# A change to a kernel

A Trainium2 kernel in raw Bass. Each change is traced through the code before it is run; then its result is given, and at the end why.

## The kernel

This version passes the check below. Parts that the changes do not touch are left out, as marked.

~~~python
from contextlib import ExitStack
import numpy as np
import concourse.bass as bass
from concourse import mybir
ALU = mybir.AluOpType
ACT = mybir.ActivationFunctionType
AX = mybir.AxisListType
F32 = mybir.dt.float32
BF16 = mybir.dt.bfloat16
F16 = mybir.dt.float16
I32 = mybir.dt.int32
I16 = mybir.dt.int16
# ... lines 13 to 24 left out
class Steps:
# ... lines 26 to 29 left out
    def leave(self, times):
        assert self.n - self.start == self.per, (self.n - self.start, self.per)
        self.n = self.start + self.per * times
        self.i = None
# ... lines 34 to 43 left out
def two_layers_kernel(nc, x, itok, ctxT, ctxO, mask, w_redT, wgT, W1, b1, W2, b2,
                      WqT, bq, WkT, bk, WvT, bv, bvc, WoT, bo, gate_w, up_w, down_w, s_in, s_in_down, out):
    NT, D = x.shape
    NB, S = ctxT.shape[1], ctxT.shape[3]
# ... lines 48 to 52 left out
    NTILE = NT // P
# ... lines 54 to 68 left out
    HD = D // NH
# ... lines 70 to 75 left out
    NXT = NTILE + 5
# ... lines 77 to 80 left out
    with es:
# ... lines 82 to 94 left out
        before = sb("before", [P, P])
# ... lines 96 to 103 left out
        epsc = sb("epsc", [P, 1])
        tscr = sb("tscr", [P, 1])
# ... lines 106 to 205 left out
        X2 = sb("X2", [P, NXT, D], F32, ec)
        st2 = sb("st2", [P, NXT, 6], F32, ec)
        mv2 = sb("mv2", [P, NXT, 2], F32, ec)
        sd2 = sb("sd2", [P, NXT], F32, ec)
        rs2 = sb("rs2", [P, NXT], F32, ec)
        nm2 = sb("nm2", [P, NXT], F32, ec)
# ... lines 212 to 274 left out
        s_v, s_p = sem("s_v"), sem("s_p")
# ... lines 276 to 291 left out
        s_cx = [sem(f"s_cx{k}") for k in range(NTILE // 4)]
        s_cst, s_csd = sem("s_cst"), sem("s_csd")
# ... lines 294 to 305 left out
        s_dst, s_dsd, s_xq, s_xqT, s_xqe, s_gm, s_um, s_sil, s_hq, s_hT, s_hTe, s_dn, s_y = [
            sem(n) for n in ("s_dst", "s_dsd", "s_xq", "s_xqT", "s_xqe", "s_gm", "s_um", "s_sil", "s_hq", "s_hT", "s_hTe",
                             "s_dn", "s_y")]
        s_h, s_gs, s_nm2, s_x4 = sem("s_h"), sem("s_gs"), sem("s_nm2"), sem("s_x4")
# ... lines 310 to 316 left out
        def _(sp):
# ... lines 318 to 362 left out
            with sp.Fori(0, NG2 // 2 - 1) as i:
# ... lines 364 to 372 left out
            for t in range(0, NTILE, 4):
# ... lines 374 to 378 left out
            with sp.Fori(0, NTILE // 4) as i:
# ... lines 380 to 383 left out
            for k in range(2):
                sp.wait_ge(s_out[k], 16 * (NTILE // 4) + 16)
        @block.gpsimd
        def _(pool):
# ... lines 388 to 401 left out
            pool.memset(epsc[:], EPS)
            pool.memset(tscr[:], 1.0)
# ... lines 404 to 442 left out
            with pool.Fori(0, NG2 // 2) as i:
# ... lines 444 to 453 left out
            pool.memset(mv2[:], 0.0)
            pool.memset(X2[:, 0:1, :], 0.0)
            pool.memset(X2[:, NTILE + 1:NXT, :], 0.0).then_inc(s_kbz, 1)
            pool.wait_ge(s_flag, 1)
            narrow = pool.value_load(flag[0:1, 0:1], min_val=0, max_val=1)
            with pool.If(narrow == 1):
# ... lines 460 to 466 left out
                def batch(b, p=None):
                    if p is not None:
                        pool.wait_ge(n_kv, p)
                        context(b + 3)
# ... lines 471 to 473 left out
                with pool.Fori(0, NB // 2 - 2) as i:
                    batch(i * 2 + 1, p=i + 2)
            with pool.Else():
                pool.sem_inc(s_cv, 1)
                with pool.Fori(0, NB) as b:
                    pool.wait_ge(s_cv, b + 1)
                    pool.tensor_copy(cb[:], ctxs[:, bass.ds(b, 1), :, 0:S].rearrange("p o c s -> p (o c) s")).then_inc(s_cb, 1)
                pool.wait_ge(s_cv, NB + 1)
            pool.wait_ge(s_wmx, 1)
            pool.partition_all_reduce(gmx[:, 3:6], gmx[:, 0:3], P, bass.bass_isa.ReduceOp.max).then_inc(s_war, 1)
            pool.drain().then_inc(s_cdone, 1)
        @block.scalar
        def _(act):
            act.wait_ge(s_const, N_CONST)
            act.activation(tscr[:], epsc[:], ACT.Sqrt)
            act.wait_ge(s_pe0, 2)
            act.activation(rnorm[:, 0, :], bank[7][:, 0:E2], ACT.Sqrt).then_inc(s_sq0, 1)
            act.wait_ge(s_gw, 1)
            for c in range(DC):
                ins = act.copy(ctxs[:, 0:NB, c, S:S + E2], gwp[:, c, 0:E2].unsqueeze(1).broadcast_to([P, NB, E2]))
            ins.then_inc(s_gwc, 1)
            for b in range(2):
                act.wait_ge(s_ge1, b + 1)
                act.copy(gexT[:, b, :], bank[4 + b]).then_inc(s_get, 1)
            def evacuate(g):
                for p in range(count1(g) // 2):
                    act.wait_ge(s_t, g * 2 + (p + 1))
                    for z in range(2):
                        ins = act.copy(xz[g % 2][:, 2 * p:2 * p + 2, z, :, z * PU:(z + 1) * PU],
                                       bank[p][:].rearrange("p (u c t) -> p u c t", u=2, c=DC)[..., z * PU:(z + 1) * PU])
                    ins.then_inc(s_xt, 1)
            def deviations(g, k):
                act.wait_ge(s_st[k], g + 1)
                var = row[g % 3][:, :, C_MR + 1] if k else mv[:, g % 3, :, 1]
                act.activation(var, var, ACT.Sqrt, bias=epsc[:, 0:1]).then_inc(s_sd[k], 1)
            def normalised(g):
                act.wait_ge(s_nmr, g + 1)
                for u in range(count1(g)):
                    ins = act.activation(xn0[:, u, :], xg[g % NXG][:, u, :], ACT.Identity, bias=nmr[:, g % 2, u:u + 1],
                                         scale=rs[:, g % 2, u:u + 1])
                    if u % 2:
                        ins.then_inc(s_xn, 1)
            deviations(0, 0)
            normalised(0)
            deviations(1, 0)
            evacuate(0)
            normalised(1)
            for g in range(NG):
                if g + 1 < NG:
                    evacuate(g + 1)
                if g + 2 < NG:
                    deviations(g + 2, 0)
                    normalised(g + 2)
                deviations(g, 1)
            act.wait_ge(s_ziv, 1)
            for e in range(1, E2, 2):
                r = act.value_load(zi[0:1, e:e + 1], min_val=0, max_val=E2 * R2)
                act.dma_start(rows_d[bass.ds(r, P), :], zeros[:]).then_inc(s_zd, 16)
            act.activation(tscr[:], tscr[:], ACT.Gelu)
            def scores_rows(g, h):
                act.wait_ge(s_dl, g + 1)
                act.activation(th[:], dl[:], ACT.Tanh, scale=0.5).then_inc(s_th, 1)
                for p in range(2):
                    act.wait_ge(s_tb, g * 2 + (p + 1))
                    act.copy(xt[h][:, 2 * p:2 * p + 2].rearrange("p u c t -> p (u c t)"), bank[p][:]).then_inc(s_xtb, 1)
            scores_rows(0, 0)
            with act.Fori(0, NG2 // 2) as i:
                for h in range(2):
                    g = i * 2 + h
                    def gelu(u):
                        act.wait_ge(s_hb, g * 4 + (u + 1))
                        act.activation(hid[:, u, :], hid[:, u, :], ACT.Gelu).then_inc(s_ge, 1)
                    def hidden_out(u):
                        act.wait_ge(s_ht, g * 4 + (u + 1))
                        act.copy(hidT[:, u % 2].rearrange("p c t -> p (c t)"), bank[4 + u % 2][:]).then_inc(s_hte, 1)
                    gelu(0)
                    gelu(1)
                    hidden_out(0)
                    gelu(2)
                    hidden_out(1)
                    gelu(3)
                    scores_rows(g + 1, 1 - h)
                    hidden_out(2)
                    hidden_out(3)
            act.wait_ge(s_x2, 4 * NG2)
# ... lines 559 to 568 stand in the diff
            act.wait_ge(s_flag, 1)
            narrow = act.value_load(flag[0:1, 0:1], min_val=0, max_val=1)
            with act.If(narrow == 1):
                def rows_norm(bt):
                    act.wait_ge(n_ct, bt)
                    for q in range(2):
                        t = bt * 2 + (q + 1)
                        act.activation(xn3[:, q, :], X2[:, bass.ds(t, 1), :].rearrange("p o d -> p (o d)"), ACT.Identity,
                                       bias=nm2[:, bass.ds(t, 1)], scale=rs2[:, bass.ds(t, 1)]).then_inc(n_xn, 1)
                def rows_out(bt):
                    act.wait_ge(n_ct, bt + 1)
                    act.copy(xt3[:].rearrange("p c s -> p (c s)"), bank[6][:]).then_inc(n_xt, 1)
                def queries_out(bt, h):
                    act.wait_ge(n_q, bt + 1)
                    for c in range(DC):
                        ins = act.activation(nQT[h][:, c, :], bank[6][:, c * S:(c + 1) * S], ACT.Identity,
                                             bias=bq4[:, c:c + 1], scale=HD ** -0.5)
                    ins.then_inc(n_qe, 1)
                def values_out(b, q):
                    act.wait_ge(n_cT, b * 2 + (q + 1))
                    act.copy(ctxoT[:].rearrange("p c q -> p (c q)"), bank[0][:, 0:DC * P]).then_inc(n_cTe, 1)
                def exps(b, q):
                    for k in range(2):
                        act.wait_ge(n_sub, b * 4 + (2 * q + k + 1))
                        half = nS[q][:, HG * k:HG * k + HG, :]
                        ins = act.activation(half, half, ACT.Exp)
                    ins.then_inc(n_exp, 1)
                def probs_out(b, q):
                    act.wait_ge(n_pT, b * 2 + (q + 1))
                    act.copy(nPT[q][:], turned).then_inc(n_pTe, 1)
                def keys_out(p):
                    act.wait_ge(n_kv, p + 1)
                    act.wait_ge(n_kb, p * 2)
                    for c in range(DC):
                        ins = act.activation(nK[:, c], bank[1][:, c * 2 * KW:(c + 1) * 2 * KW].rearrange("p (b s) -> p b s", b=2),
                                             ACT.Identity, bias=bkS[:, c:c + 1])
                    ins.then_inc(n_kc, 1)
                def context_out(b, h, first=False):
                    if not first:
                        act.wait_ge(n_pv, b * 2 - 2)
                    V4 = bank[1][KW * h:KW * h + KW, D:2 * D].rearrange("p (n t w) -> p n t w", t=2, w=HD)
                    for t in range(2):
                        ins = act.copy(nVB[h][KW * t:KW * t + KW, :, VW * t:VW * t + HD], V4[:, :, t, :])
                    ins.then_inc(n_va, 1)
                def batch(b, h, first=False, second=False, p=None, last=False, end=False):
                    if not first:
                        probs_out(b - 1, 1)
                        values_out(b - 1, 0)
                    if not last and not end:
                        queries_out(b + 1, 1 - h)
                        if b is not NB - 2:
                            rows_norm(b + 2)
                    if not end:
                        exps(b, 0)
                    if not last and not end:
                        context_out(b + 1, 1 - h, first=first)
                    if not first:
                        values_out(b - 1, 1)
                    if not end:
                        probs_out(b, 0)
                    if not last and not end and b is not NB - 2:
                        rows_out(b + 2)
                    if p is not None:
                        keys_out(p)
                    if not end:
                        exps(b, 1)
                act.wait_ge(s_nm2, 1)
                rows_norm(0)
                act.wait_ge(n_kv, 1)
                for c in range(DC):
                    ins = act.activation(nK[:, c], bank[1][:, c * 2 * KW:(c + 1) * 2 * KW].rearrange("p (b s) -> p b s", b=2),
                                         ACT.Identity, bias=bkS[:, c:c + 1])
                ins.then_inc(n_kc, 1)
                rows_out(0)
                queries_out(0, 0)
                act.wait_ge(s_kbz, 3)
# ... lines 645 to 663 stand in the diff
                    for c in range(DC):
                        act.wait_ge(s_cq, b * DC + (c + 1))
                        act.activation(QT[:, c, :], bank[1 + c % 2][:, 0:S], ACT.Identity, bias=bq4[:, c:c + 1],
                                       scale=HD ** -0.5).then_inc(s_cqe, 1)
                    for j in range(2 * NC4):
                        act.wait_ge(s_sub, b * 8 + (j + 1))
                        act.activation(sm[:, j % 2], sm[:, j % 2], ACT.Exp).then_inc(s_exp, 1)
                        act.wait_ge(s_pT, b * 8 + (j + 1))
                        for k in range(2):
                            ins = act.copy(pt[:, 4 * k:4 * k + 4, :].rearrange("p k q -> p (k q)"), bank[5 + k][:])
                        ins.then_inc(s_pTe, 1)
                        if j % NC4 == NC4 - 1:
                            act.wait_ge(s_cT, b * 2 + (j // NC4 + 1))
                            act.copy(ctxoT[:].rearrange("p c q -> p (c q)"), bank[0][:, 0:DC * P]).then_inc(s_cTe, 1)
                act.wait_ge(s_fin, 2 * NB)
            act.drain().then_inc(s_cdone, 1)
            act.wait_ge(s_dst, 1)
            act.activation(sd2[:], mv2[:, :, 1], ACT.Sqrt, bias=epsc[:, 0:1]).then_inc(s_dsd, 1)
            act.activation(tscr[:], tscr[:], ACT.Silu)
            def rows_norm(g):
                for u in range(4):
                    t = g * 4 + (u + 1)
                    ins = act.activation(x4[:, u, :], X2[:, bass.ds(t, 1), :].rearrange("p o d -> p (o d)"), ACT.Identity,
                                         bias=nm2[:, bass.ds(t, 1)], scale=rs2[:, bass.ds(t, 1)])
                ins.then_inc(s_x4, 1)
                act.wait_ge(s_x4, g + 1)
                act.activation(absx, top(x4[:].rearrange("p u d -> p (u d)")), ACT.Abs).then_inc(s_ax, 1)
# ... lines 691 to 697 stand in the diff
                    act.wait_ge(s_wT, 2 * n + k + 1)
                    ins = act.copy((gT, uT)[n][:, :, k * 512:(k + 1) * 512],
                                   bank[k][:].bitcast(BF16).rearrange("p (c o) -> p c o", c=DC))
                    ins.then_inc(s_wTe, 1)
            def x_out(g):
                act.wait_ge(s_xqT, g + 1)
                act.copy(xqT[:].rearrange("p u c t -> p (u c t)"), bank[0][:].bitcast(BF16)).then_inc(s_xqe, 1)
            def silu(t, u, first=False):
                for k in range(2):
                    act.wait_ge(s_gm, 2 * t + (k + 1))
                    if not first:
                        act.wait_ge(s_h, 2 * t + (k - 3))
                    act.activation(sil[:, u % 2, k * 512:(k + 1) * 512], bank[2 + k][:], ACT.Silu,
                                   scale=gmx[:, 8:9]).then_inc(s_sil, 1)
            def hidden_size(t, u):
                act.wait_ge(s_h, 2 * t + 2)
                act.activation(absh[:, u * FF:(u + 1) * FF], top(hh[u // 2][:, (u % 2) * FF:(u % 2 + 1) * FF]),
                               ACT.Abs).then_inc(s_ah, 1)
            def hidden_half(g, p):
                act.wait_ge(s_vh, g * 2 + (p + 1))
                act.mul(hf[p][:], top(wraw[:, p, :]), ABOVE).then_inc(s_fh, 1)
            act.wait_ge(s_gs, 1)
            rows_half(0)
            x_out(0)
            rows_norm(1)
            for u in range(4):
                silu(u, u, first=u < 2)
                if u:
                    hidden_size(u - 1, u - 1)
            hidden_size(3, 3)
            for t in range(DC):
                act.wait_ge(s_wT, 4 + t + 1)
                act.copy(dT[:, :, t * P:(t + 1) * P], bank[t][:].bitcast(BF16)
                         .rearrange("p (c o) -> p c o", c=FT)).then_inc(s_wTe, 1)
            def hidden_out(g, u):
                act.wait_ge(s_hT, g * 4 + (u + 1))
                act.copy(hqT[:, u % 2].rearrange("p c t -> p (c t)"), bank[(6, 0, 6, 6)[u]][:].bitcast(BF16)).then_inc(s_hTe, 1)
            def group(i, first=False, last=False):
                t = i * 4 + 4
                rows_half(i + 1)
                if not first:
                    hidden_out(i - 1, 2)
                hidden_half(i, 0)
                if not first:
                    hidden_out(i - 1, 3)
                x_out(i + 1)
                hidden_half(i, 1)
                silu(t, 0)
                silu(t + 1, 1)
                hidden_size(t, 0)
                silu(t + 2, 2)
                hidden_size(t + 1, 1)
                silu(t + 3, 3)
                hidden_size(t + 2, 2)
                hidden_size(t + 3, 3)
                if not last:
                    rows_norm(i + 2)
                hidden_out(i, 0)
                hidden_out(i, 1)
            NGR = NTILE // 4
            group(0, first=True)
            with act.Fori(0, NGR - 3) as i:
                group(i + 1)
            group(NGR - 2, last=True)
            for p in range(2):
                hidden_out(NGR - 2, 2 + p)
                hidden_half(NGR - 1, p)
            for u in range(4):
                hidden_out(NGR - 1, u)
        @block.tensor
        def _(pe):
            pe.wait_ge(s_const, 2)
            pe.wait_ge(s_dv0, 1)
            pe.matmul(bank[0][:, 0:E1], before[:], ohs[:, 0, :], start=True, stop=True)
            pe.matmul(bank[0][:, E1:2 * E1], before[:], ohs[:, 1, :], start=True, stop=False)
            pe.matmul(bank[0][:, E1:2 * E1], ones[:], ohs[:, 0, :], start=False, stop=True)
            for c in range(2):
                ins = pe.matmul(bank[1][0:E1, 0:1], ohs[:, c, :], ones[:, 0:1], start=c == 0, stop=c == 1)
            ins.then_inc(s_pe0, 1)
            pe.wait_ge(s_cen, 1)
# ... lines 778 to 858 left out
            with pe.Fori(0, NG2 // 2) as i:
# ... lines 860 to 909 left out
            with pe.If(narrow == 1):
# ... lines 911 to 937 left out
                def score(b, h, q, first=False):
# ... lines 939 to 946 left out
                    for c in range(DC):
                        for k in range(4):
                            w = slice(32 * k, 32 * k + 32)
# ... lines 950 to 985 left out
                def batch(b, h, first=False, p=None, last=False, end=False):
                    if not first:
                        probs_in(b - 1, 1, last=end)
                        project_turn(b - 1, 0)
                    if not last and not end:
                        queries(b + 1)
                    if not first:
                        project(b - 1, 0)
                    if not end:
                        score(b, h, 1, first=first)
                    if not first:
                        weigh(b - 1, 1 - h, 1)
                    if not end:
                        probs_in(b, 0)
                    if not first:
                        project_turn(b - 1, 1)
                    if not last and not end and b is not NB - 2:
                        rows_in(b + 2)
                    if p is not None:
                        keys_values(p)
                    if not first:
                        project(b - 1, 1)
                    if not last and not end:
                        score(b + 1, 1 - h, 0)
                    if not end:
                        weigh(b, h, 0, first=first)
# ... lines 1012 to 1019 left out
                batch(0, 0, first=True, p=1)
                with pe.Fori(0, NB // 2 - 2) as i:
                    batch(i * 2 + 1, 1)
                    batch(i * 2 + 2, 0, p=i + 2)
                batch(NB - 3, 1)
                batch(NB - 2, 0)
                batch(NB - 1, 1, last=True)
                batch(NB, 0, end=True)
                pe.wait_ge(n_fin, 2 * NB + 1)
            with pe.Else():
                with pe.Fori(0, NB) as b:
# ... lines 1031 to 1170 left out
            NGR = NTILE // 4
# ... lines 1172 to 1174 left out
            with pe.Fori(0, NGR - 2) as k:
# ... lines 1176 to 1186 left out
        def _(v):
# ... lines 1188 to 1380 left out
                st.link(v.scalar_tensor_tensor(niF[:, 1, :], R[:, :, C_ID], -1.0, niF[:, 1, :], ALU.add, ALU.add))
                v.tensor_copy(niU[:, h, :], niF[:, 1, :])
                v.wait_ge(s_th, g + 1)
                ts(num[:], th[:], 1.0, None, ALU.add)
                st.link(ts(den[:], th[:], -1.0, 1.0, ALU.mult, ALU.add))
                st.link(v.reciprocal(den[:], den[:]))
                st.link(tt(num[:], num[:], den[:], ALU.mult))
                st.link(red(sco[:, 0, :], num[:], AX.X, ALU.add))
                st.link(v.reciprocal(sco[:, 1 + h, :], sco[:, 0, :]))
                v.sem_inc(s_idle, 1)
            next_rows(0, 0, 0)
            next_scores(0, 0)
            with v.Fori(0, NG2 // 2) as i:
                st.enter(i, 2 * 8)
                for h in range(2):
                    g = i * 2 + h
                    def context_size():
                        red(boundc[:, bass.ds(g, 1)], ctxs[:, bass.ds(i * 3 + 2 * h, 2), :, 0:S].rearrange("p b c s -> p (b c) s"),
                            AX.XY, ALU.max, apply_absolute_value=True)
                    def expert(u):
                        return v.value_load(b_exp[0:1, bass.ds(g * 4 + u, 1)], min_val=0, max_val=E2 - 1)
                    def hidden(u):
                        ex = expert(u)
                        v.wait_ge(s_h1, g * 4 + (u + 1))
                        tt(hid[:, u, :], bank[2 + u % 2][:], b1s[:, bass.ds(ex, 1), :].rearrange("p o s -> p (o s)"),
                           ALU.add).then_inc(s_hb, 1)
                    def outs(u):
                        ex = expert(u)
                        v.wait_ge(s_o, g * 4 + (u + 1))
                        tt(oT[:, u % 2, :], bank[6 + u % 2][:, 0:D], b2s[:, bass.ds(ex, 1), :].rearrange("p o s -> p (o s)"),
                           ALU.add).then_inc(s_ot, 1)
                        v.wait_ge(s_ot, g * 4 + (u + 1))
                        v.scalar_tensor_tensor(row[h][:, u, 0:D], oT[:, u % 2, :], sco[:, 1 + h, u:u + 1], row[h][:, u, 0:D],
                                               ALU.mult, ALU.add).then_inc(s_x2, 1)
                    hidden(0)
                    hidden(1)
                    hidden(2)
                    context_size()
                    outs(0)
                    next_rows(g + 1, 1 - h, i + h)
                    hidden(3)
                    next_scores(g + 1, 1 - h)
                    outs(1)
                    outs(2)
                    outs(3)
                st.leave(NG2 // 2)
            v.wait_ge(s_x2, 4 * NG2)
            red(bound[:, 2:3], boundc[:], AX.X, ALU.max).then_inc(s_bnd, 1)
            v.drain().then_inc(s_bdone, 1)
            v.wait_ge(s_bndT, 1)
            red(boundm[:], bank[6][0:8, 0:P], AX.X, ALU.max).then_inc(s_bnd, 1)
            v.wait_ge(s_bndT, 2)
            st.link(v.tensor_copy(boundA[:], bank[6][0:1, P:P + 8]))
            q1, k1, c1, bq1, bk1, m1, g1 = (boundA[0:1, n:n + 1] for n in range(7))
            st.link(v.scalar_tensor_tensor(mrow[0:1, 0, 0:1], q1, 512.0, bq1, ALU.mult, ALU.add))
            st.link(tt(mrow[0:1, 1, 0:1], c1, k1, ALU.mult))
            st.link(v.scalar_tensor_tensor(mrow[0:1, 1, 0:1], mrow[0:1, 1, 0:1], 256.0, bk1, ALU.mult, ALU.add))
            st.link(tt(mrow[0:1, 2, 0:1], mrow[0:1, 0, 0:1], mrow[0:1, 1, 0:1], ALU.mult))
            st.link(ts(mrow[0:1, 2, 0:1], mrow[0:1, 2, 0:1], float(HD) / 2, 400.0, ALU.mult, ALU.add))
            st.link(v.scalar_tensor_tensor(mrow[0:1, 0, 0:1], m1, 1.0e-6, g1, ALU.mult, ALU.add))
            st.link(tt(mrow[0:1, 2, 0:1], mrow[0:1, 2, 0:1], mrow[0:1, 0, 0:1], ALU.add))
            ts(flag[:], mrow[0:1, 2, 0:1], 0.0, None, ALU.is_lt).then_inc(s_flag, 1)
            v.wait_ge(s_flag, 1)
            narrow = v.value_load(flag[0:1, 0:1], min_val=0, max_val=1)
            def all_rows(done):
                v.sem_inc(s_idle, 1)
                for t in range(1, NTILE + 1):
                    ins = v.bn_aggr(mv2[:, t, :], st2[:, t, :])
                ins.then_inc(done, 1)
            v.wait_ge(s_bdone, 3)
            v.wait_ge(s_kbz, 1)
            def some_stats(k, steps):
                v.wait_ge(s_cx[k], 16)
                v.sem_inc(s_idle, 1)
                for t in range(1 + 4 * k, 5 + 4 * k):
                    ins = v.bn_stats(st2[:, t, :], X2[:, t, :])
                steps.link(ins)
                v.sem_inc(s_idle, 1)
                for t in range(1 + 4 * k, 5 + 4 * k):
                    ins = v.bn_aggr(mv2[:, t, :], st2[:, t, :])
# ... lines 1461 to 1467 stand in the diff
            def normed(out_, t):
                src = X2[:, bass.ds(t + 1, 1), :].rearrange("p o d -> p (o d)")
                if len(out_.shape) == 3:
                    src = src.rearrange("p (b k) -> p b k", k=BLOCK)
                return ts(out_, src,
                          mv2[:, bass.ds(t + 1, 1), 0:1].rearrange("p o d -> p (o d)"), rs2[:, bass.ds(t + 1, 1)],
                          ALU.subtract, ALU.mult)
            def weight_sizes():
                v.wait_ge(s_wl, 16 * 5)
                for n in range(3):
                    ins = red(gmx[:, n:n + 1], wraw[:, n, :], AX.X, ALU.max, apply_absolute_value=True)
                ins.then_inc(s_wmx, 1)
            with v.If(narrow == 1):
                stn = Steps(v, s_vn)
                v.wait_ge(s_kbz, 3)
                def keys_in(p, b, h):
                    v.wait_ge(n_kc, p + 1)
                    tt(nKB[h][:].rearrange("p c (t s) -> p c t s", t=2), nK[:, :, h, :].unsqueeze(2).broadcast_to([P, DC, 2, KW]),
                       own2[:].unsqueeze(1).unsqueeze(3).broadcast_to([P, DC, 2, KW]), ALU.mult).then_inc(n_kb, 1)
                def masked(b, q):
                    v.wait_ge(n_S, b * 2 + (q + 1))
                    tt(nS[q][:].rearrange("p (k m) s -> p k m s", k=4), scored.rearrange("p k (m s) -> p k m s", m=4),
                       maskS[:, q, S - KW:S].unsqueeze(1).unsqueeze(1).broadcast_to([P, 4, 4, KW]), ALU.add).then_inc(n_add, 1)
                def shift(b, q):
                    v.wait_ge(n_add, b * 2 + (q + 1))
                    red(nM[q][:], nS[q][:], AX.X, ALU.max).then_inc(n_max, 1)
                    v.wait_ge(n_max, b * 2 + (q + 1))
                    for k in range(2):
                        half = nS[q][:, HG * k:HG * k + HG, :]
                        tt(half, half, bc(nM[q][:, HG * k:HG * k + HG], KW), ALU.subtract).then_inc(n_sub, 1)
                def divide(b, q):
                    v.wait_ge(n_pv, b * 2 + (q + 1))
                    O3 = bank[7][:, 0:NH * VW].rearrange("p (h w) -> p h w", w=VW)
                    stn.link(v.reciprocal(rsum[:], O3[:, :, HD]))
                    tt(nC[q][:].rearrange("p (h w) -> p h w", w=HD), O3[:, :, 0:HD], bc(rsum[:], HD),
                       ALU.mult).then_inc(n_cn, 1)
                def add_rows(b, q):
                    v.wait_ge(n_wo, b * 2 + (q + 1))
                    stn.link(tt(fo[:], bank[0][:, D:2 * D], boS[:], ALU.add))
                    xr = X2[:, bass.ds(b * 2 + (q + 1), 1), :].rearrange("p o d -> p (o d)")
                    tt(xr, fo[:], xr, ALU.add).then_inc(n_fin, 1)
                def new_stats(b, q):
                    v.wait_ge(n_fin, b * 2 + (q + 2))
                    return v.bn_stats(st2[:, bass.ds(b * 2 + (q + 1), 1), :].rearrange("p o w -> p (o w)"),
                                      X2[:, bass.ds(b * 2 + (q + 1), 1), :].rearrange("p o d -> p (o d)"))
                stn.link(red(own2[:], ownh[:].rearrange("p (r t) -> p t r", t=2), AX.X, ALU.add))
                inverse_rows(0, stn)
                keys_in(0, 0, 0)
                some_stats(1, stn)
                v.wait_ge(n_bo, 1)
                tt(boS[:], boS[:], bank[7][:, 0:D], ALU.add).then_inc(n_fin, 1)
# ... lines 1519 to 1549 stand in the diff
                add_rows(b - 1, 0)
                new_stats(b - 1, 0)
                masked(b, 1)
                divide(b - 1, 1)
                shift(b, 1)
                weight_sizes()
                add_rows(b - 1, 1)
                new_stats(b - 1, 1)
                for q in range(2):
                    divide(b, q)
                    add_rows(b, q)
                    ins = new_stats(b, q)
                stn.link(ins)
                all_rows(s_dst)
            with v.Else():
# ... lines 1565 to 1572 stand in the diff
                        normed(xn3[:, q, :], b * 2 + q).then_inc(s_cxn, 1)
                    for n in range(DC):
                        v.wait_ge(s_ck, b * DC + (n + 1))
                        v.scalar_tensor_tensor(KB[:, n, :].rearrange("p (h s) -> p h s", h=HG), bm(bank[1 + n][:, 0:S], HG),
                                               bkS[:, n:n + 1], bc(ownh[:], S), ALU.add, ALU.mult).then_inc(s_cke, 1)
                    v.wait_ge(s_cv, b + 2)
                    for k in range(2):
                        ins = tt(V[:, k, :], bank[3 + k][:, 0:NH * VW], bvS[:], ALU.add)
                    ins.then_inc(s_cve, 1)
                    for j in range(2 * NC4):
                        q, c = j // NC4, j % NC4
                        v.wait_ge(s_S, b * 8 + (j + 1))
                        if j >= 2:
                            v.wait_ge(s_pT, b * 8 + (j - 1))
                        for k in range(2):
                            ins = tt(sm[:, j % 2, 2 * k:2 * k + 2, :], bank[3 + k][:].rearrange("p (m s) -> p m s", m=2),
                                     bm(maskS[:, q, :], 2), ALU.add)
                        ins.then_inc(s_add, 1)
                        v.wait_ge(s_add, b * 8 + (j + 2))
                        stg.link(red(nm[:, j % 2, :], sm[:, j % 2], AX.X, ALU.max))
                        tt(sm[:, j % 2], sm[:, j % 2], bc(nm[:, j % 2, :], S), ALU.subtract).then_inc(s_sub, 1)
                        if c == NC4 - 1:
                            v.wait_ge(s_pv, b * 8 + (j + 1))
                            O3 = bank[7][:, 0:NH * VW].rearrange("p (h w) -> p h w", w=VW)
                            stg.link(v.reciprocal(rsum[:], O3[:, :, HD]))
                            tt(ctxo[:].rearrange("p (h w) -> p h w", w=HD), O3[:, :, 0:HD], bc(rsum[:], HD), ALU.mult).then_inc(s_cn, 1)
                            v.wait_ge(s_wo, b * 2 + (q + 1))
                            stg.link(tt(fo[:], bank[1][:, 0:D], boS[:], ALU.add))
                            xr = X2[:, bass.ds(b * 2 + (q + 1), 1), :].rearrange("p o d -> p (o d)")
                            tt(xr, fo[:], xr, ALU.add).then_inc(s_fin, 1)
                    stg.leave(NB)
                weight_sizes()
                v.wait_ge(s_fin, 2 * NB)
                for t in range(1, NTILE + 1):
                    ins = v.bn_stats(st2[:, t, :], X2[:, t, :])
                stg.link(ins)
                all_rows(s_dst)
            v.drain().then_inc(s_cdone, 1)
            v.wait_ge(s_cdone, 4)
            v.wait_ge(s_dsd, 1)
            st.link(v.reciprocal(rs2[:], sd2[:]))
            st.link(ts(rs2[:], rs2[:], gmx[:, 6:7], 1.0 / FP4_MAX, ALU.mult, ALU.mult))
            v.scalar_tensor_tensor(nm2[:], mv2[:, :, 0], -1.0, rs2[:], ALU.mult, ALU.mult).then_inc(s_nm2, 1)
            def scales(parts):
                n, spans = 0, []
                for src, nt, nb, gs in parts:
                    spans.append(slice(n, n + nt * nb))
                    n += nt * nb
                amax, e8, m8_, sc8, inv8, tmp = (blk[:, r, 0:n] for r in range(6))
                for (src, nt, nb, gs), o in zip(parts, spans):
                    ins = red(amax[:, o].rearrange("p (t b) -> p t b", t=nt), src.rearrange("p t k b -> p t b k"),
                              AX.X, ALU.max, apply_absolute_value=True)
                st.link(ins)
                for (src, nt, nb, gs), o in zip(parts, spans):
                    ins = ts(tmp[:, o], amax[:, o], 1.0 / FP4_MAX, gs, ALU.mult, ALU.mult)
                st.link(ins)
                st.link(ts(amax, tmp, FP8_MAX, None, ALU.min))
                st.link(ts(e8.bitcast(I32), amax.bitcast(I32), 0x7F800000, None, ALU.bitwise_and))
                st.link(ts(m8_, e8, FP8_NORM, 1.5 * 2.0 ** 20, ALU.max, ALU.mult))
                st.link(tt(tmp, amax, m8_, ALU.add))
                st.link(tt(sc8, tmp, m8_, ALU.subtract))
                st.link(ts(tmp, sc8, FP8_TINY, None, ALU.max))
                st.link(v.reciprocal(inv8, tmp))
                ts(blkb[:, 0:n], sc8, 1.0 / FINE, None, ALU.mult)
                for (src, nt, nb, gs), o in zip(parts, spans):
                    ins = ts(inv8[:, o], inv8[:, o], gs, FINE, ALU.mult, ALU.mult)
                st.link(ins)
            def values(*parts, fill=None):
                room = ((qb1[:], qb2[:]), (wraw[:, 2, 0:NQ // 2].bitcast(F16), wraw[:, 2, NQ // 2:NQ].bitcast(F16)))
                last = [None, None]
                def each(op):
                    for k, (dst, src, a, nt, nb, o, read, done) in enumerate(parts):
                        if last[k]:
                            st.need(last[k])
                        n = nt * nb * BLOCK
                        last[k] = st.put(op(parts[k], room[k][0][:, 0:n], room[k][1][:, 0:n]))
                def v4(ap, part):
                    return ap.rearrange("p (t k b) -> p t k b", t=part[3], k=BLOCK)
                def spread(ap, part):
                    nt, nb, o = part[3:6]
# ... lines 1653 to 1703 left out
            rows_c, hid_c = slice(0, NBX), slice(NBX, NBX + NBH)
            pair_c = [slice(NBX + p * NBH // 2, NBX + (p + 1) * NBH // 2) for p in range(2)]
# ... lines 1706 to 1746 left out
            def group(g, later):
# ... lines 1748 to 1750 left out
                block_scales(slice(0, NBX + NBH))
# ... lines 1752 to 1782 left out
            with v.Fori(0, NTILE // 4 - 2) as i:
                st.enter(i, 19)
                group(i + 1, True)
                st.leave(NTILE // 4 - 2)
            g = NTILE // 4 - 1
# ... lines 1788 to 1798 left out
def kernel(x, itok_S_0_31, ctx_1024, mask_1x1xSxS2_fk1, L0_ffn_w_red, L0_ffn_wg, L0_ffn_W1, L0_ffn_b1, L0_ffn_W2,
# ... lines 1800 to 1805 left out
    B, S, D = x.shape
    NH, HD = 16, D // 16
# ... lines 1808 to 1817 left out
    def part(a, axis):
# ... lines 1819 to 1825 left out
    arrays = {
# ... lines 1827 to 1837 left out
        "WqT": c(part(L1_xattn_Wq, 1)),
        "bq": c(A(L1_xattn_bq).reshape(D // P, P).T),
        "WkT": c(part(L1_xattn_Wk, 1)),
# ... lines 1841 to 1861 left out
~~~

## The check

Each version is built for the chip and then run in the instruction-level simulator with its race detector on. The run must end, and the outputs must be finite and agree with the reference within bounds. A version can fail by a data race, a semaphore race, a deadlock, NaN or inf, wrong values, a read of memory that it has not written, or a refusal by the build. The simulator fills memory that was never written with NaN and refuses most reads of bytes that still belong to an earlier tile.

## Change 1, to the kernel above

~~~diff
--- before.py
+++ after.py
@@ -559,10 +559,12 @@
             act.drain().then_inc(s_bdone, 1)
             act.wait_ge(s_cst, 1)
             act.activation(sd2[:, 0:5], mv2[:, 0:5, 1], ACT.Sqrt, bias=epsc[:, 0:1]).then_inc(s_csd, 1)
-            def other_rows():
-                act.wait_ge(s_cst, NTILE // 4)
-                act.activation(sd2[:, 5:NXT], mv2[:, 5:NXT, 1], ACT.Sqrt, bias=epsc[:, 0:1]).then_inc(s_csd, 1)
-                act.activation(tscr[:], tscr[:], ACT.Exp)
+            def other_rows(part, exp=True):
+                act.wait_ge(s_cst, (3, NTILE // 4)[part - 1])
+                r = slice(5, 13) if part == 1 else slice(13, NXT)
+                act.activation(sd2[:, r], mv2[:, r, 1], ACT.Sqrt, bias=epsc[:, 0:1]).then_inc(s_csd, 1)
+                if exp:
+                    act.activation(tscr[:], tscr[:], ACT.Exp)
             act.wait_ge(s_cw, 16 * 10)
             act.mul(bq4[:], bqS[:], 0.25).then_inc(s_add, 1)
             act.wait_ge(s_add, 1)
@@ -645,19 +647,26 @@
                 context_out(0, 0, first=True)
                 rows_norm(1)
                 rows_out(1)
-                other_rows()
+                other_rows(1)
                 act.wait_ge(s_nm2, 2)
                 batch(0, 0, first=True, p=1)
-                with act.Fori(0, NB // 2 - 2) as i:
-                    batch(i * 2 + 1, 1)
-                    batch(i * 2 + 2, 0, p=i + 2)
+                batch(1, 1)
+                batch(2, 0, p=2)
+                batch(3, 1)
+                other_rows(2)
+                act.wait_ge(s_nm2, 3)
+                batch(4, 0, p=3)
+                with act.Fori(0, NB // 2 - 4) as i:
+                    batch(i * 2 + 5, 1)
+                    batch(i * 2 + 6, 0, p=i + 4)
                 batch(NB - 3, 1)
                 batch(NB - 2, 0)
                 batch(NB - 1, 1, last=True)
                 batch(NB, 0, end=True)
                 act.wait_ge(n_fin, 2 * NB + 1)
             with act.Else():
-                other_rows()
+                other_rows(1, exp=False)
+                other_rows(2, exp=False)
                 with act.Fori(0, NB) as b:
                     act.wait_ge(s_ct, b + 1)
                     act.copy(xt3[:].rearrange("p c s -> p (c s)"), bank[0][:]).then_inc(s_cxt, 1)
@@ -691,7 +700,7 @@
             def rows_half(g):
                 act.wait_ge(s_vx, g + 1)
                 act.mul(xf, top(x4[:].rearrange("p u d -> p (u d)")), ABOVE).then_inc(s_fx, 1)
-            act.wait_ge(s_nm2, 3)
+            act.wait_ge(s_nm2, 4)
             rows_norm(0)
             for n in range(2):
                 for k in range(2):
@@ -1461,7 +1470,7 @@
                 ins.then_inc(s_cst, 1)
             def inverse_rows(part, steps):
                 v.wait_ge(s_csd, part + 1)
-                r = (slice(0, 5), slice(5, NXT))[part]
+                r = (slice(0, 5), slice(5, 13), slice(13, NXT))[part]
                 steps.link(v.reciprocal(rs2[:, r], sd2[:, r]))
                 v.scalar_tensor_tensor(nm2[:, r], mv2[:, r, 0], -1.0, rs2[:, r], ALU.mult, ALU.mult).then_inc(s_nm2, 1)
             some_stats(0, st)
@@ -1519,31 +1528,39 @@
                 some_stats(2, stn)
                 masked(0, 0)
                 shift(0, 0)
-                for k in range(3, 6):
-                    some_stats(k, stn)
+                inverse_rows(1, stn)
                 keys_in(0, 1, 1)
                 masked(0, 1)
                 shift(0, 1)
-                for k in range(6, NTILE // 4):
-                    some_stats(k, stn)
-                inverse_rows(1, stn)
+                some_stats(3, stn)
                 masked(1, 0)
                 v.wait_ge(n_fin, 1)
-                with v.Fori(0, NB // 2 - 1) as i:
+                def batch(b, h, p, between=None, behind=None):
+                    divide(b - 1, 0)
+                    shift(b, 0)
+                    keys_in(p, b + 1, 1 - h)
+                    if between:
+                        between()
+                    add_rows(b - 1, 0)
+                    masked(b, 1)
+                    new_stats(b - 1, 0)
+                    divide(b - 1, 1)
+                    shift(b, 1)
+                    if behind:
+                        behind()
+                    add_rows(b - 1, 1)
+                    masked(b + 1, 0)
+                    new_stats(b - 1, 1)
+                batch(1, 1, 1, between=lambda: some_stats(4, stn), behind=lambda: some_stats(5, stn))
+                batch(2, 0, 1, between=lambda: some_stats(6, stn), behind=lambda: some_stats(7, stn))
+                batch(3, 1, 2)
+                inverse_rows(2, stn)
+                batch(4, 0, 2)
+                with v.Fori(0, NB // 2 - 3) as i:
                     stn.enter(i, 8)
-                    for b, h, p in ((i * 2 + 1, 1, i + 1), (i * 2 + 2, 0, i + 1)):
-                        divide(b - 1, 0)
-                        shift(b, 0)
-                        keys_in(p, b + 1, 1 - h)
-                        add_rows(b - 1, 0)
-                        masked(b, 1)
-                        new_stats(b - 1, 0)
-                        divide(b - 1, 1)
-                        shift(b, 1)
-                        add_rows(b - 1, 1)
-                        masked(b + 1, 0)
-                        new_stats(b - 1, 1)
-                    stn.leave(NB // 2 - 1)
+                    batch(i * 2 + 5, 1, i + 3)
+                    batch(i * 2 + 6, 0, i + 3)
+                    stn.leave(NB // 2 - 3)
                 b = NB - 1
                 divide(b - 1, 0)
                 shift(b, 0)
@@ -1565,8 +1582,8 @@
                 stg = Steps(v, s_vg)
                 for k in range(1, NTILE // 4):
                     some_stats(k, stg)
-                inverse_rows(0, stg)
-                inverse_rows(1, stg)
+                for k in range(3):
+                    inverse_rows(k, stg)
                 with v.Fori(0, NB) as b:
                     stg.enter(b, 8 + 2 * 2)
                     for q in range(2):
~~~

### Trace

1. The diff in order.
- Scalar `other_rows(part, exp)`: its single Sqrt over `mv2[5:NXT]` becomes two, 5:13 at `s_cst` 3 and 13:NXT at `s_cst` NTILE//4. Each increments `s_csd`; the Exp on `tscr` becomes optional.
- Scalar narrow path: batches 1 to 4 are peeled, with `other_rows(2)` and a wait for `s_nm2` 3 before batch 4. The loop is NB//2-4 trips from batch 5. The Else path calls both parts.
- Scalar FFN start: the `s_nm2` wait goes from 3 to 4.
- Vector `inverse_rows`: three slices.
- Vector narrow path: `inverse_rows(1)` moves up, `some_stats` 3 to 7 are spread out, batches 1 to 4 are peeled, and the loop is NB//2-3 trips.
- Vector Else path: three `inverse_rows` calls.

2. Does the hard-coded `some_stats` list reach NTILE//4? The calls are k=0, 1, 2, 3, then 4, 5 in batch 1 and 6, 7 in batch 2, eight in all. The definition of NT is left out. The bank slices `c * S` and `D:2 * D` give D=S=256 and DC=2, so a batch is two tiles. `context_size` reads `ctxs[:, bass.ds(i * 3 + 2 * h, 2)]`; with five trips it ends at 4*3+2+2=16, which is consistent with NB=16 and NTILE=32, hence eight groups and NXT=37. The printed lines agree with this size without proving it.

3. Batch coverage with NB=16. Scalar: batches 0 to 4, then 4 trips giving 5,6 / 7,8 / 9,10 / 11,12, then 13, 14, 15 and the end call 16. Key pairs: batch 2 takes p=2, batch 4 p=3, batch 6 p=0+4, batch 12 p=7; the old rule at batch 2j was p=j+1, which matches. Vector: batches 1 to 4, then 5 trips 5,6 to 13,14, then b=15. The pairs are 1,1,2,2 and then i+3, that is 3,3 to 7,7, equal to the old `i + 1` series. No batch is skipped or repeated.

4. Does the step assertion hold? `stn.enter(i, 8)` demands eight links per trip. A batch has two `divide` calls and two `add_rows` calls, one link each, so two batches make 8. `between` and `behind` are None inside the loop. The extra links of the peeled batches come before `enter`, so the assertion is satisfied.

5. Slices and ownership. `some_stats(k)` fills rows 1+4k to 4+4k: k=1 gives 5..8, k=2 gives 9..12, k=3 gives 13..16, k=7 gives 29..32. Part 1 reads `mv2[5:13]` after `s_cst` 3, so k=0, 1, 2 are complete. Part 2 reads 13:37 after `s_cst` 8; rows 33..36 come from Pool's `mv2` memset, which Vector awaits with `v.wait_ge(s_kbz, 1)` before it starts the statistics. Scalar inherits that order through `s_cst`. While part 1 reads, Vector may write only rows from 13 up, so the bytes are disjoint.

6. `inverse_rows(1)` waits `s_csd` 2 and `inverse_rows(2)` waits 3. Scalar gives one increment for 0:5, then one per part, so exactly 3. The reciprocal's `rs2` is linked before the `nm2` instruction reads it; the `mv2` read after `bn_aggr` on Vector is closed by `s_cst` then `s_csd`. The Trainium skill's Vector page says the DRAIN does not by itself make a same-engine read-after-write safe; here semaphores carry it.

7. Can Scalar read rows of `rs2`/`nm2` too early? `rows_norm(bt)` reads t=2bt+1 and 2bt+2. Before part 1, `rows_norm(0)` and `rows_norm(1)` use rows 1..4, covered by `s_nm2` 1. Batch 0 normalises rows 5,6 after `s_nm2` 2. Batch 3 calls `rows_norm(5)`: rows 11,12, the last of 5:13. Batch 4 calls `rows_norm(6)`: rows 13,14, just after `act.wait_ge(s_nm2, 3)`. Batch 13 reads rows 31,32. The X2 rows are ordered as well, since Vector waited `s_cx[k]` before the corresponding `s_nm2`. Vector's write of 13:37 can overlap only Scalar reads of rows up to 12.

8. First possible cycle: Vector waits in `inverse_rows(1)` before `keys_in(0, 1, 1)`. Scalar reaches `other_rows(1)` after `rows_out(1)`, needing `n_ct` 2, `n_kv` 1 and `s_kbz` 3. The old Scalar code reached this point while Vector could be no further than its own later stop, and the TensorE prologue is left out. The printed prerequisites are transposes of rows 0 and 1 and key/value projection, not `masked(0,1)`. `s_cst` 3 was already given by `some_stats(2)`. No dependence of the prologue on Vector's later work is printed.

9. Second possible cycle: `inverse_rows(2)` after Vector batch 3, against Scalar's `other_rows(2)` after its batch 3. Scalar batch 3 ends in `exps(3, 1)`, needing `n_sub` 16, which Vector's `shift(3, 1)` gives inside batch 3. Vector's `add_rows(2, 1)` needs `values_out(2, 1)`, in Scalar batch 3. Its `masked(4, 0)` needs `n_S` 9; TensorE issues `score(4, .., 0)` at the end of its batch 3, after `rows_in(5)` and `project(2, 1)`. Those need `rows_norm(5)`, `queries_out(4)` and `values_out(2, 1)`, all in Scalar batch 3. The keys come from `keys_in(2, 4, 0)`, needing `n_kc` 3 from `keys_out(2)` in Scalar batch 2. Neither side needs the other's batch 4. `s_cst` 8 is reached in Vector batch 2. The two engines meet and go on.

10. Spread statistics against `new_stats`: batch 1 runs `some_stats(4)` and `(5)`, rows 17..24, while `add_rows(0, q)` and `new_stats(0, q)` touch rows 1,2; batch 2 uses rows 25..32 against 3,4. No row of `st2` or X2 is shared. The DMAs into X2 are awaited by `s_cx`; the issuing lines on the sync queue are left out and unchanged.

11. End counts. `s_nm2` gets three from `inverse_rows` on either path and one from the final `nm2` write, so 4 is met only by the last, and the FFN `rows_norm(0)` sees final values. Other waits on `s_nm2` in left-out lines are not visible. `all_rows` rewrites `mv2` only after `s_csd` 3 was seen, so Scalar's reads are finished. In the Else path Scalar waits 3 then 8, and Vector issues all eight before the inverses.

12. `tscr` is only a table warmer. The second Exp in place gives a finite value, with many handshakes in batches 0 to 3 between the two; the Else path's missing Exp removes no data. The ScalarE page says the compiler places table loads, so Sqrt between Exps costs only time.

13. Weighing: the riskiest new access is Scalar's read of `nm2`/`rs2` rows 13,14 in batch 4, closed by `act.wait_ge(s_nm2, 3)`; the riskiest wait is `inverse_rows(2)`, closed by step 9. What stays open is the unseen prologue and the group count of eight. The forecast is a pass.

Verdict before the run: it passes the check (chance of passing: 88 in 100).

### Result

The version passed the check. It also gave the right result on a Trainium2 chip.

## Why change 1 passed

A near version failed with a data race:

~~~text
RaceCondition: Single-core race (core 0)
WRITE(rs2) without proper synchronization with prior op READ(rs2) which is Activation instruction #485, but this WRITE is only synchronized with Activation instructions through #483.
Prior Instruction I-1862 : ACT Activation wait:S[s_nm2]>=3 out=[dt.float32@x4_set:[[1024, 128], [1, 256]]] in=[dt.float32@X2_set+256:[[9472, 128], [1, 256]], dt.float32@nm2_set+1:[[37, 128], [1, 1]], dt.float32@rs2_set+1:[[37, 128], [1, 1]], 0] func=ActivationFunctionType.Identity 
Current Instruction I-8587 : DVE Reciprocal wait:S[s_dsd]>=1 out=[dt.float32@rs2_set:[[37, 128], [1, 37]]] in=[dt.float32@sd2_set:[[37, 128], [1, 37]]]  update:S[s_v]++1
~~~

From that version to this one:

~~~diff
--- before.py
+++ after.py
@@ -560,9 +560,10 @@
             act.wait_ge(s_cst, 1)
             act.activation(sd2[:, 0:5], mv2[:, 0:5, 1], ACT.Sqrt, bias=epsc[:, 0:1]).then_inc(s_csd, 1)
-            def other_rows(part):
+            def other_rows(part, exp=True):
                 act.wait_ge(s_cst, (3, NTILE // 4)[part - 1])
                 r = slice(5, 13) if part == 1 else slice(13, NXT)
                 act.activation(sd2[:, r], mv2[:, r, 1], ACT.Sqrt, bias=epsc[:, 0:1]).then_inc(s_csd, 1)
-                act.activation(tscr[:], tscr[:], ACT.Exp)
+                if exp:
+                    act.activation(tscr[:], tscr[:], ACT.Exp)
             act.wait_ge(s_cw, 16 * 10)
             act.mul(bq4[:], bqS[:], 0.25).then_inc(s_add, 1)
@@ -665,6 +666,6 @@
                 act.wait_ge(n_fin, 2 * NB + 1)
             with act.Else():
-                other_rows(1)
-                other_rows(2)
+                other_rows(1, exp=False)
+                other_rows(2, exp=False)
                 with act.Fori(0, NB) as b:
                     act.wait_ge(s_ct, b + 1)
@@ -700,5 +701,5 @@
                 act.wait_ge(s_vx, g + 1)
                 act.mul(xf, top(x4[:].rearrange("p u d -> p (u d)")), ABOVE).then_inc(s_fx, 1)
-            act.wait_ge(s_nm2, 3)
+            act.wait_ge(s_nm2, 4)
             rows_norm(0)
             for n in range(2):
~~~

The easiest place to break is the handover of `rs2` and `nm2` to the feed-forward part. The old code had two `inverse_rows` calls, so `s_nm2` reached 3 only at the final `nm2` write. This version has three calls. They bring `s_nm2` to 3 before the last statistics exist, and the final write makes it 4. `act.wait_ge(s_nm2, 4)` therefore holds Scalar's FFN `rows_norm(0)` until Vector has rewritten both buffers.

The near version kept `act.wait_ge(s_nm2, 3)` there. Its message names that read: I-1862, `wait:S[s_nm2]>=3`, writing `x4_set` from `X2_set+256`, `nm2_set+1` and `rs2_set+1`. The unordered write is I-8587, the Vector Reciprocal over all 37 columns of `rs2`, waiting on `s_dsd`. That wait covers Scalar only through #483, likely the `sd2` Sqrt that increments `s_dsd`; the read is #485.

The rule comes from the code and the message: once a producer adds increments ahead of the one that a wait means, an unchanged threshold is met by an earlier one. The `exp=False` edits touch only `tscr`, so they do not bear on this race.

The other risk, `nm2` rows 13 and 14 in batch 4, is closed by the wait for `s_nm2` 3 placed before it.

The trace in hindsight. The forecast was right. Step 11 decided it: three increments from `inverse_rows` plus the final one make 4 "met only by the last". The near version's message confirms that count. Step 13 ranks the batch 4 read as riskiest; the pair that raced was the one in step 11.

One remark in step 2 is false: `NT, D = x.shape` is printed, and only the shape itself is not. Step 8's list of waits is incomplete: `queries_out(0, 0)` also needs `n_q` 1.

Step 2 inferred the sizes, since the input shapes are not printed. The message's 37 columns and inner 256 settle NXT=37, hence NTILE=32, and D=256. Step 8 rested on the unseen TensorE prologue; the pass and the right chip result show no hang in the runs made.

To carry over. When a change splits one signalled step into several on the same semaphore, recount every later wait on it, including those far away in another phase, and check that each threshold is reached only by the increment it means.
